# A change to a kernel

A Trainium2 kernel in raw Bass for eight cores. Each change is traced through the code before it is run; then its result is given, and at the end why.

## The inputs

The reference program's inputs, by name, type and shape, before any split over the cores:

~~~text
x: float32 [8, 256, 128]
ctx_512: float32 [8, 1601, 64]
L0_xattn_Wq: float32 [128, 128]
L0_xattn_bq: float32 [128]
L0_xattn_Wk: float32 [64, 128]
L0_xattn_bk: float32 [128]
L0_xattn_Wv: float32 [64, 128]
L0_xattn_bv: float32 [128]
L0_xattn_Wo: float32 [128, 128]
L0_xattn_bo: float32 [128]
L0_ffn_gamma1: float32 [128]
L0_ffn_Wq: float32 [128, 128]
L0_ffn_bq: float32 [128]
L0_ffn_Wdown: float32 [128, 64]
L0_ffn_bdown: float32 [64]
L0_ffn_Wup: float32 [64, 256]
L0_ffn_bup: float32 [256]
L0_ffn_Wo: float32 [128, 128]
L0_ffn_bo: float32 [128]
L0_ffn_gamma2: float32 [128]
L0_ffn_Wg: float32 [128, 8]
L0_ffn_bg: float32 [8]
L0_ffn_We: float32 [8, 128, 128]
L1_xattn_Wq: float32 [128, 1024]
L1_xattn_Wk: float32 [64, 1024]
L1_xattn_Wv: float32 [64, 1024]
L1_xattn_Wo: float32 [1024, 128]
L1_xattn_bo: float32 [128]
L1_ffn_w1: float32 [512, 128]
L1_ffn_conv_w: float32 [512, 1, 3]
L1_ffn_conv_b: float32 [512]
L1_ffn_w2: float32 [128, 512]
L2_xattn_Wq: float32 [128, 128]
L2_xattn_bq: float32 [128]
L2_xattn_Wk: float32 [64, 128]
L2_xattn_bk: float32 [128]
L2_xattn_Wv: float32 [64, 128]
L2_xattn_bv: float32 [128]
L2_ffn_macro_w: float32 [128, 4]
L2_ffn_micro_w: float32 [4, 128, 2]
L2_ffn_gate_w: float32 [8, 128, 256]
L2_ffn_up_w: float32 [8, 128, 256]
L2_ffn_down_w: float32 [8, 256, 128]
L3_xattn_Wq: float32 [128, 128]
L3_xattn_Wkv: float32 [256, 64]
L3_xattn_Wo: float32 [128, 128]
L3_ffn_gate_w: float32 [32, 128]
L3_ffn_gate_bias: float32 [32]
L3_ffn_w_gate: float32 [32, 64, 128]
L3_ffn_w_up: float32 [32, 64, 128]
L3_ffn_w_down: float32 [32, 128, 64]
L3_ffn_sh_gate: float32 [128, 128]
L3_ffn_sh_up: float32 [128, 128]
L3_ffn_sh_down: float32 [128, 128]
~~~

## The kernel

This version passes the check below. Parts that the changes do not touch are left out, as marked.

~~~python
import math
from contextlib import ExitStack
import concourse.bass as bass
from concourse import mybir
F32 = mybir.dt.float32
F16 = mybir.dt.float16
BF16 = mybir.dt.bfloat16
ALU = mybir.AluOpType
ACT = mybir.ActivationFunctionType
AX = mybir.AxisListType
P = 128
CORES = 8
B, S, D, DC, LK = 1, 256, 128, 64, 1601
NT = B * S // P
QT = S // P
# ... lines 16 to 39 left out
        first = last = None
        for k, handle in enumerate(sorted(taken, key=lambda h: h.num)):
            first = handle.num if k == 0 or handle.num != last + 1 else first
            last = handle.num
            runs[first] = last
        for first, last in runs.items():
            nc.gpsimd.sem_clear(range(first, last + 1))
        nc.all_engine_barrier()
    def sem(n):
        handle = stack.enter_context(nc.semaphore(f"{name}_{n}"))
        taken.append(handle)
        return handle
    runs = {}
    stack.callback(clear)
    return sem
class Weights:
    def __init__(self, nc, stack, name, sources, views, room):
        self.tile, self.loads, self.each, start = {}, [], {}, 0
        self.nc, self.stack, self.name, self.sources = nc, stack, name, sources
        self.arrived = stack.enter_context(nc.semaphore(f"{name}_weights"))
        for n, src in sources.items():
            shape, parts = views.get(n, (src.shape, [tuple(slice(None) for _ in src.shape)]))
            words = math.prod(shape[1:])
            tile = room[0:shape[0], start:start + words]
            self.tile[n] = tile if len(shape) == 2 else tile.rearrange("p (a b) -> p a b", a=shape[1])
            self.loads += [(self.tile[n][part], src) for part in parts]
            start += words
        self.all = 16 * len(self.loads)
    def tiles(self, *names):
        return [self.tile[n] for n in names]
    def load_each(self, sp, *names):
        for n in names:
            self.each[n] = self.stack.enter_context(self.nc.semaphore(f"{self.name}_{n}_here"))
            sp.dma_start(self.tile[n], self.sources[n]).then_inc(self.each[n], 16)
    def load_part(self, sp, n, key, part):
        self.each[key] = self.stack.enter_context(self.nc.semaphore(f"{self.name}_{key}_here"))
        sp.dma_start(self.tile[n][:, part, :], self.sources[n][:, part, :]).then_inc(self.each[key], 16)
    def load(self, sp):
        for dst, src in self.loads:
# ... lines 79 to 87 stand in the diff
        self.nc, self.g, self.stats, self.xn = nc, g, sb("stats", [P, NT, 6]), sb("xn", [P, NT, D])
        self.stats_done, self.moments_done, self.std_done = sem("stats_done"), sem("moments_done"), sem("std_done")
        self.rstd_done, self.xn_done, self.turned, self.xnT_done = sem("rstd_done"), sem("xn_done"), sem("xn_turned"), sem("xnT_done")
    def by_vector(self, dve):
        nc, g, stats = self.nc, self.g, self.stats
        for t in range(NT):
            nc.vector.bn_stats(stats[:, t, :], g.x[:, t, :]).then_inc(self.stats_done, 1)
        for t in range(NT):
            dve.wait_ge(self.stats_done, t + 1)
            nc.vector.bn_aggr(g.mv[:, t, :], stats[:, t, :]).then_inc(self.moments_done, 1)
        dve.wait_ge(self.std_done, 1)
        nc.vector.reciprocal(g.rstd[:, :], g.std[:, :]).then_inc(self.rstd_done, 1)
        dve.wait_ge(self.rstd_done, 1)
        for t in range(NT):
            nc.vector.tensor_scalar(self.xn[:, t, :], g.x[:, t, :], g.mv[:, t, 0:1], g.rstd[:, t:t + 1], ALU.subtract, ALU.mult).then_inc(self.xn_done, 1)
    def root(self, act):
        nc, g = self.nc, self.g
        act.wait_ge(self.moments_done, NT)
        nc.scalar.activation(g.std[:, :], g.mv[:, :, 1], ACT.Sqrt, bias=g.cols[:, 0:1]).then_inc(self.std_done, 1)
    def turn(self, pe, bank):
        for t in range(NT):
            pe.wait_ge(self.xn_done, t + 1)
            self.nc.tensor.transpose(bank[:, t * P:(t + 1) * P], self.xn[:, t, :], self.g.ident[:, :]).then_inc(self.turned, 1)
    def turned_out(self, act, bank):
        act.wait_ge(self.turned, NT)
        self.nc.scalar.activation(self.g.xnT[:, 0, :], bank[:, 0:S], ACT.Copy).then_inc(self.xnT_done, 1)
class ExpertSplit:
    PARTS, RAW, MOST = 4, 3, 5
    def __init__(self, nc, g, stack, sem, name, w):
        self.nc = nc
        self.raw = [stack.enter_context(nc.sbuf_tensor(f"{name}_raw_w{k}", [P, self.MOST, P], F32)) for k in range(self.RAW)]
        self.jobs = []
        for parts, n in zip([*g.experts["w16"], [g.experts["sel"]]], ("wg", "wu", "wd", "sel")):
            rows_, chunks = w[n].shape[0], w[n].shape[1]
            for k in range(self.PARTS):
                self.jobs.append((w[n], rows_, slice(k * chunks // self.PARTS, (k + 1) * chunks // self.PARTS), parts))
# ... lines 124 to 149 left out
        before = [k for k in range(job) if len(self.jobs[k][3]) == 2]
# ... lines 151 to 158 left out
def small_attention(nc, g, name, w, ahead, scale, experts, first=None):
    H, DH, HG, W = 16, 8, 4, 32
    G, HV, MROW = H // HG, DH + 1, 0
    N = HG * P
    SB, MB, PB = 2, 3, 4
# ... lines 164 to 167 left out
    WIDTHS = [(0, 512), (512, 512), (1024, 512), (1536, LK - 1536)]
    TAIL = len(WIDTHS) - 1
    with ExitStack() as c:
        sem = semaphores(nc, c, name)
        sb = lambda n, s, d=F32: c.enter_context(nc.sbuf_tensor(f"{name}_{n}", s, d))
        pb = lambda n, s: c.enter_context(nc.psum_tensor(f"{name}_{n}", s, F32))
# ... lines 174 to 187 left out
        warm = sb("warm", [P, 1])
        split = ExpertSplit(nc, g, c, sem, name, experts)
        stage = sb("stage", [DC, LK]) if first else None
        ps_s, ps_m = [pb(f"ps_s{i}", [P, 2 * N]) for i in range(SB)], [pb(f"ps_m{i}", [P, 512]) for i in range(MB)]
        ps_o = pb("ps_o", [P, P])
# ... lines 193 to 213 left out
        timed += [(head - 3, dict(kind="Q1", g=0)), (head - 2.9, dict(kind="QD", g=0))]
# ... lines 215 to 225 left out
        for u in range(G * QT):
# ... lines 227 to 229 left out
            q2 = dict(kind="Q2", **f)
# ... lines 231 to 233 left out
            for i, (j, k) in enumerate(pieces):
                timed.append((window + i * KT / len(pieces), dict(kind="M", j=j, piece=k, first=i == 0, **f)))
# ... lines 236 to 246 left out
        incs = {"S": dict(qk=1, ex=1), "PV": dict(pv=1), "M": dict(mm=1, mr=1), "MF": dict(nm=1), "K": {}, "K0": {}, "KD": {}, "KW": {}, "WS": {}, "V": {}, "QA": {},
                "Q1": dict(mj=1, mf=1), "QD": {}, "Q2": dict(mj=1, mf=1),
                "A": dict(ac=1), "TA": {}, "T": dict(mj=1, mf=1, rc=1), "W": dict(mj=1, mf=1), "O": dict(mj=1, mf=1), "B": {}, "E": {}}
        plan = Plan(timed, incs, dict(qk=0, ex=0, pv=PB, mm=0, mr=0, nm=0, mj=0, mf=1, ac=0, rc=0))
        sides = {(op["kind"], op["u"]): op for op in plan.steps if op["kind"] == "Q2"}
        turns = [op for op in plan.steps if op["kind"] in ("S", "K", "V", "QA")]
        for i, op in enumerate(turns):
            op["slot"], op["prior"] = ps_s[i % SB], turns[i - SB] if i >= SB else None
# ... lines 255 to 266 left out
        lent = [op for op in plan.steps if op["kind"] in ("M", "Q1", "Q2", "T", "W", "O")]
        for i, op in enumerate(lent):
            op["bank"], op["before"] = ps_m[i % MB], lent[i - MB] if i >= MB else None
        turn_bank = ps_m[MB - 1]
        def bank_free(engine, op):
            before = op["before"]
            if before and before["kind"] == "M":
# ... lines 274 to 298 left out
        def _(pe):
# ... lines 300 to 317 left out
            def keep_busy(times, bank=ps_m[1]):
                for k in range(times):
                    nc.tensor.matmul(bank[:, 0:P], g.ones[:, :], g.ones[:, :], start=True, stop=True)
# ... lines 321 to 326 left out
            def turn_back(op, bank, groups):
                taken = g.ident[:, :].rearrange("p (h r) -> p h r", r=W)[:, :, 0:HV]
                for gg in groups:
                    r = nc.tensor.matmul(bank[:, gg * HG * HV:(gg + 1) * HG * HV].rearrange("p (h d) -> p h d", d=HV),
                                         acc[:, gg, op["q"] * P:(op["q"] + 1) * P], taken, start=True, stop=True)
                return r
            def emit(op):
# ... lines 334 to 344 left out
                elif k == "PV":
# ... lines 346 to 353 left out
                    for i, t in enumerate(CHUNKS[op["chunk"]]):
                        n = rows(t)
                        for j in range(HG):
                            h0 = (op["g"] * HG + j) * HV
                            r = nc.tensor.matmul(ps_o[W * j:W * j + HV, 0:P], v[0:n, t, h0:h0 + HV],
                                                 prob[0:n, m % PB, i * N + j * P:i * N + (j + 1) * P], start=t == 0, stop=t == KT - 1)
                    r.then_inc(pv, 1)
                elif k == "M":
# ... lines 362 to 372 left out
                    bank, (k0, n) = op["bank"], WIDTHS[op["piece"]]
                    if op["u"] == 0 and op["piece"] == 0:
                        keep_busy(1, bank)
                    for i in range(HG if op["piece"] == TAIL else 1):
                        r = nc.tensor.matmul(bank[:, i * n:(i + 1) * n], q16[:, op["g"], op["j"] + i, op["q"] * P:(op["q"] + 1) * P],
# ... lines 378 to 400 left out
                elif k == "TA":
                    bank_free(pe, op["last"])
                    pe.wait_ge(ac, (G - 1) * QT)
                    turn_back(op, op["last"]["bank"], range(G - 1))
                elif k in ("Q1", "Q2", "T", "W", "O"):
                    bank_free(pe, op)
                    pe.wait_ge(mf, at(op, "mf", 1))
                    if k == "Q1":
# ... lines 409 to 411 left out
                        r = nc.tensor.matmul(op["bank"][:, 0:S], wq[:, op["g"], :], g.xnT[:, 0, :], start=True, stop=True)
                    elif k == "Q2":
                        pe.wait_ge(nm, at(op, "nm"))
                        for j in range(HG):
                            r = nc.tensor.matmul(op["bank"][MROW:MROW + 1, j * P:(j + 1) * P], negm[:, op["par"], j:j + 1], g.ident16[:, :], start=True, stop=True)
                    elif k == "T":
                        pe.wait_ge(ac, op["u"] + 1)
                        r = turn_back(op, op["bank"], range(G) if op["u"] < G * QT - 1 else [G - 1])
                    elif k == "W":
                        r = nc.tensor.transpose(op["bank"][:, 0:P], on[:, op["q"], :], g.ident[:, :])
                    elif k == "O":
                        weights_here(pe, "wo")
                        r = nc.tensor.matmul(op["bank"][:, 0:D], onT[:, op["q"] * P:(op["q"] + 1) * P], wo[:, :], start=True, stop=True)
# ... lines 425 to 427 left out
        def _(act):
            if first:
# ... lines 430 to 432 left out
                nc.scalar.activation(warm[:, :], g.ones[:, 0:1], ACT.Sqrt)
# ... lines 434 to 469 left out
            def emit(op):
                k = op["kind"]
                if k == "S":
# ... lines 473 to 476 left out
                    nc.scalar.activation(prob[0:n, m % PB, 0:width], op["slot"][0:n, 0:width], ACT.Exp).then_inc(ex, 1)
# ... lines 478 to 492 left out
                elif k == "Q1":
                    act.wait_ge(mj, at(op, "mj"))
                    nc.scalar.activation(qneg[:, :], op["bank"][:, 0:S], ACT.Identity, bias=bqn[:, 0:1], scale=g.cols[:, 9:10]).then_inc(qx, 1)
                    nc.scalar.activation(qf[:, 0, :], op["bank"][:, 0:S], ACT.Identity, bias=bqs[:, 0:1], scale=g.cols[:, 1:2]).then_inc(mf, 1)
                elif k == "QA":
                    nc.scalar.activation(warm[:, :], g.cols[:, 0:1], ACT.Exp)
# ... lines 499 to 502 left out
                elif k == "Q2":
                    act.wait_ge(mj, at(op, "mj"))
                    nc.scalar.activation(q16[MROW:MROW + 1, op["g"], :, op["q"] * P:(op["q"] + 1) * P],
                                         op["bank"][MROW:MROW + 1, 0:N].rearrange("p (j q) -> p j q", j=HG), ACT.Copy).then_inc(mf, 1)
                elif k == "E":
                    split.round(act, op["job"])
                elif k == "A":
                    act.wait_ge(pv, at(op, "pv"))
                    nc.scalar.activation(acc[:, op["g"], op["q"] * P:(op["q"] + 1) * P], ps_o[:, 0:P], ACT.Copy).then_inc(ac, 1)
                    if op["u"] == G * QT - 1:
                        root_ready(nc, g)
                elif k == "W":
                    act.wait_ge(mj, at(op, "mj"))
                    nc.scalar.activation(onT[:, op["q"] * P:(op["q"] + 1) * P], op["bank"][:, 0:P], ACT.Copy).then_inc(mf, 1)
            plan.run(emit)
        @block.vector
        def _(dve):
            dve.sem_inc(mf, 1)
            nc.vector.memset(ps_o[:, :], 0.0).then_inc(out_zeroed, 1)
            if first:
                nc.vector.memset(g.ones[:, :], 1.0).then_inc(ones_made, 1)
# ... lines 524 to 556 left out
            def emit(op):
                k = op["kind"]
                if k == "M":
# ... lines 560 to 562 left out
                    bank, n = op["bank"], WIDTHS[op["piece"]][1]
                    if op["piece"] == TAIL:
                        nc.vector.reduce_max(mx[:, op["par"], :, TAIL], bank[:, 0:HG * n].rearrange("p (j n) -> p j n", n=n), AX.X).then_inc(mr, 1)
                    else:
                        nc.vector.reduce_max(mx[:, op["par"], op["j"], op["piece"]:op["piece"] + 1], bank[:, 0:n], AX.X).then_inc(mr, 1)
# ... lines 568 to 573 left out
                elif k == "MF":
                    dve.wait_ge(mr, at(op, "mr"))
                    if op["u"] >= 2:
                        dve.wait_ge(mj, at(sides["Q2", op["u"] - 2], "mj"))
# ... lines 578 to 582 left out
                elif k == "T":
                    dve.wait_ge(mj, at(op, "mj"))
                    heads = op["bank"][:, 0:H * HV].rearrange("p (h r) -> p h r", r=HV)
# ... lines 586 to 589 left out
                elif k == "O":
# ... lines 591 to 593 left out
                    nc.vector.tensor_tensor(g.x[:, op["q"], :], op["bank"][:, 0:D], g.x[:, op["q"], :], ALU.add).then_inc(mf, 1)
# ... lines 595 to 640 left out
                elif k == "E":
                    split.rest(pool, op["job"])
            plan.run(emit)
def wide_attention(nc, g, name, w, ahead, H, HG, DH, scale, combined, biased):
    G = H // HG
    C1 = DC + 1
    N = HG * S
    PAIR = 2 // HG
    PB, SB, MB = 8, 3, 3
    POOLED = 9
    SV = KT - POOLED + 1
    total = B * G
    with ExitStack() as c:
        sem = semaphores(nc, c, name)
        sb = lambda n, s, d=F32: c.enter_context(nc.sbuf_tensor(f"{name}_{n}", s, d))
        pb = lambda n, s: c.enter_context(nc.psum_tensor(f"{name}_{n}", s, F32))
        wq, wk, wv, bo = w.tiles("wq", "wk", "wv", "bo")
        wo = w.tile["wo"] if combined else None
        bq = w.tile["bq"] if biased else None
        wqk = sb("wqk", [P, H, P])
        bqk = sb("bqk", [1, P]) if biased else None
        wvo = sb("wvo", [P, G, D])
        k_a, k_b, v = g.ctx_a, g.ctx_b, g.ctx_v
        q_a, q_b = sb("q_a", [P, 4, N], F16), sb("q_b", [C1, 4, N], F16)
        mx, negm = sb("mx", [P, QT, HG, NP_]), sb("negm", [P, QT, HG], F16)
        prob = sb("prob", [P, PB, N])
        sum_p, sum_v = sb("sum_p", [P, 2, N]), sb("sum_v", [P, 2, N])
        acc = sb("acc", [P, S])
        warm = sb("warm", [P, 1])
        norm = LayerNorm(nc, g, c, sem, name)
        xbo, rec2 = sb("xbo", [P, S]), sb("rec2", [P, QT])
        ps_s, ps_m = [pb(f"ps_s{i}", [P, 512]) for i in range(SB)], [pb(f"ps_m{i}", [P, 512]) for i in range(MB)]
        ps_o, ps_w = pb("ps_o", [P, 512]), pb("ps_w", [P, 512])
        qk, ex, pv, mm, mr, nm = sem("scores"), sem("exped"), sem("pv"), sem("maxmm"), sem("maxed"), sem("negmax")
        mj, mf, qc = sem("side"), sem("side_free"), sem("q_cast")
# ... lines 676 to 682 stand in the diff
            window = base - KT - LEAD
            f = dict(s=s, g=s % G, par=s % 2, par4=s % 4)
            q1, q2 = dict(kind="Q1", **f), dict(kind="Q2", **f)
            timed += [(window - 4.5, dict(kind="F", **f)), (window - 4, q1), (window - 3, dict(kind="Q1D", **f)), (base - LEAD - 0.1, dict(kind="MF", **f)), (base - LEAD + 0.2, q2)]
            pieces = [(j, q, k) for j in range(HG) for k in range(NP_) for q in range(QT)]
            for i, (j, q, k) in enumerate(pieces):
                timed.append((window + i * KT / len(pieces), dict(kind="M", j=j, q=q, piece=k, first=i == 0, queries=q1, **f)))
            for t in range(KT):
                timed.append((base + t - 3, dict(kind="S", t=t, queries=q2, **f)))
                behind = t + 1 if PAIR == 2 and t % 2 == 0 and t < KT - 1 else t
                timed.append((base + behind + 0.4 + 0.01 * (t % 2), dict(kind="PV", t=t, **f)))
            timed += [(base + KT - 0.4, dict(kind="A", **f)), (base + KT + 1.9, dict(kind="C", **f)),
                      (base + KT + 7.6, dict(kind="N", **f)), (base + KT + 8.9, dict(kind="ND", **f))]
        timed += [(KT * total + 11, dict(kind="O", **f)), (KT * total + 12, dict(kind="OD", **f))]
        assert total == 1 and G == 1
        incs = {"S": dict(qk=1, ex=1), "PV": dict(pv=1), "M": dict(mm=1, mr=1), "MF": dict(nm=1),
                "Q1": dict(mj=1, mf=1, qc=1), "Q1D": {}, "Q2": dict(mj=1, mf=1), "A": dict(ac=1),
                "N": dict(mj=1, mf=1), "ND": {}, "C": {}, "O": dict(mj=1, mf=1), "OD": {}, "F": dict(mj=1, mf=1)}
        plan = Plan(timed, incs, dict(qk=0, ex=SB, pv=PB, mm=0, mr=MB, nm=0, mj=0, mf=1, qc=0, ac=0))
        bo_mm, bo_added, ps_x = sem("bias_made"), sem("bias_added"), ps_m[MB - 1]
        ps_out = ps_s[0:QT]
        block = c.enter_context(nc.Block())
        @block.sync
        def _(sp):
            ahead.load(sp)
        @block.tensor
        def _(pe):
            pe.sem_inc(pv, PB)
# ... lines 711 to 718 stand in the diff
                        pe.wait_ge(mf, at(op["queries"], "mf"))
                    pe.wait_ge(ex, at(op, "ex", SB))
                    bank = ps_s[(op["count"]["qk"] - 1) % SB]
                    nc.tensor.matmul(bank[0:n, 0:N], k_a[:, t * P:t * P + n], q_a[:, op["par4"], :], start=True, stop=False)
                    nc.tensor.matmul(bank[0:n, 0:N], k_b[0:C1, t * P:t * P + n], q_b[:, op["par4"], :],
                                     start=False, stop=True).then_inc(qk, 1)
                elif k == "PV":
                    t, n = op["t"], rows(op["t"])
                    m = op["count"]["pv"] - PB - 1
                    if t == 0 and op["count"]["ac"] > 0:
                        pe.wait_ge(ac, at(op, "ac"))
                    pe.wait_ge(ex, at(op, "pv", PB - SB))
                    for j in range(HG):
                        r0 = DC * (t % 2 if PAIR == 2 else j)
                        r = nc.tensor.matmul(ps_o[r0:r0 + DC, 0:S], v[0:n, t, :],
                                             prob[0:n, m % PB, j * S:(j + 1) * S], start=t < PAIR, stop=t >= KT - PAIR)
                    r.then_inc(pv, 1)
                elif k == "M":
                    if op["first"]:
                        pe.wait_ge(mf, at(op["queries"], "mf"))
                    pe.wait_ge(mr, at(op, "mr", MB))
                    k0, n = PIECES[op["piece"]]
                    q0 = op["j"] * S + op["q"] * P
                    r0 = DC * (op["q"] % 2)
                    nc.tensor.matmul(ps_m[(op["count"]["mm"] - 1) % MB][:, 0:n], q_a[r0:r0 + DC, op["par4"], q0:q0 + P],
                                     g.ctx_hi[r0:r0 + DC, k0:k0 + n], start=True, stop=True).then_inc(mm, 1)
                elif k in ("F", "Q1", "Q2", "N", "O"):
                    pe.wait_ge(mf, at(op, "mf", 1))
                    if k == "F":
                        for j in range(HG):
                            h = op["g"] * HG + j
                            r = nc.tensor.matmul(ps_w[:, j * DC:(j + 1) * DC], wq[:, h, :], wk[:, h, :], start=True, stop=True)
                            if combined:
                                r = nc.tensor.matmul(ps_w[0:DC, 2 * DC + j * D:2 * DC + (j + 1) * D], wv[:, h, :], wo[:, h, :], start=True, stop=True)
                        if biased:
                            r = nc.tensor.matmul(ps_w[0:1, 2 * DC:3 * DC], bq[:, :], wk[:, 0, :], start=True, stop=True)
                    elif k == "Q1":
                        pe.wait_ge(norm.xnT_done, 1)
                        for j in range(HG):
                            if biased:
                                nc.tensor.matmul(ps_w[:, j * S:(j + 1) * S], bqk[:, :], g.ones2[0:1, :], start=True, stop=False)
                            r = nc.tensor.matmul(ps_w[:, j * S:(j + 1) * S], wqk[:, op["g"] * HG + j, :], g.xnT[:, 0, :],
                                                 start=not biased, stop=True)
                    elif k == "Q2":
                        pe.wait_ge(nm, at(op, "nm"))
                        for j in range(HG):
                            for q in range(QT):
                                c0 = j * S + q * P
                                r = nc.tensor.matmul(ps_w[DC:C1, c0:c0 + P], negm[:, q, j:j + 1], g.ident16[:, :], start=True, stop=True)
                    elif k == "N":
                        pe.wait_ge(sv, op["s"] * SV + 2 * SV)
                        for q in range(QT):
                            r = nc.tensor.matmul(ps_w[:, q:q + 1], sum_v[:, op["par"], q * P:(q + 1) * P], g.ones[:, 0:1], start=True, stop=True)
                    elif k == "O":
                        pe.wait_ge(ac, at(op, "ac"))
                        for q in range(QT):
# ... lines 775 to 781 stand in the diff
            plan.run(emit)
        @block.scalar
# ... lines 784 to 790 stand in the diff
            def emit(op):
                k = op["kind"]
                if k == "S":
                    t, n = op["t"], rows(op["t"])
                    act.wait_ge(qk, at(op, "qk"))
                    act.wait_ge(pv, at(op, "qk"))
                    st = op["s"]
                    if t >= PB:
                        act.wait_ge(sp_, st * POOLED + (POOLED + t - PB + 1))
                    elif t + KT - PB < POOLED:
                        act.wait_ge(sp_, st * POOLED + (t + KT - PB + 1))
                    else:
                        act.wait_ge(sv, st * SV + (t + KT - PB - POOLED + 1))
                    m = op["count"]["qk"] - 1
                    nc.scalar.activation(prob[0:n, m % PB, :], ps_s[m % SB][0:n, 0:N], ACT.Exp).then_inc(ex, 1)
                elif k == "F":
                    act.wait_ge(mj, at(op, "mj"))
                    if combined:
                        for j in range(HG):
                            nc.scalar.activation(wvo[j * DC:j * DC + DC, op["g"], :], ps_w[0:DC, 2 * DC + j * D:2 * DC + (j + 1) * D], ACT.Copy)
                    if biased:
                        nc.scalar.activation(bqk[:, :].rearrange("p (k c) -> p k c", k=2), ps_w[0:1, None, 2 * DC:3 * DC].broadcast_to([1, 2, DC]),
                                             ACT.Copy, scale=scale)
                    heads = slice(op["g"] * HG, (op["g"] + 1) * HG)
                    nc.scalar.activation(wqk[:, heads, :].rearrange("p h (k c) -> p h k c", k=2),
                                         ps_w[:, 0:HG * DC].rearrange("p (h c) -> p h c", h=HG)[:, :, None, :].broadcast_to([P, HG, 2, DC]),
                                         ACT.Copy, scale=scale).then_inc(mf, 1)
                    norm.turned_out(act, ps_o)
# ... lines 819 to 824 stand in the diff
                elif k == "A":
                    act.wait_ge(pv, at(op, "pv"))
                    nc.scalar.activation(acc[:, :], ps_o[:, 0:S], ACT.Copy).then_inc(ac, 1)
            plan.run(emit)
            root_ready(nc, g)
        @block.vector
        def _(dve):
            dve.sem_inc(mr, MB)
# ... lines 833 to 840 stand in the diff
                    t, n = op["t"], rows(op["t"])
                    m = op["count"]["pv"] - PB - 1
                    dve.wait_ge(ex, at(op, "pv", PB - SB))
                    dst = sum_v[0:n, op["par"], :]
                    if t == POOLED + 1:
                        nc.vector.tensor_tensor(dst, prob[:, (m - 1) % PB, :], prob[:, m % PB, :], ALU.add).then_inc(sv, 2)
                    else:
                        dve.wait_ge(sv, op["s"] * SV + (t - POOLED + SV))
                        nc.vector.tensor_tensor(dst, dst, prob[0:n, m % PB, :], ALU.add).then_inc(sv, 1)
                elif k == "C":
                    dve.wait_ge(sp_, op["s"] * POOLED + 2 * POOLED)
                    dve.wait_ge(sv, op["s"] * SV + 2 * SV - 1)
                    dst = sum_v[:, op["par"], :]
                    nc.vector.tensor_tensor(dst, dst, sum_p[:, op["par"], :], ALU.add).then_inc(sv, 1)
                elif k == "M":
                    if op["first"] and op["count"]["nm"] > 0:
                        dve.wait_ge(nm, at(op, "nm"))
                    dve.wait_ge(mm, at(op, "mm"))
                    n = PIECES[op["piece"]][1]
                    nc.vector.reduce_max(mx[:, op["q"], op["j"], op["piece"]:op["piece"] + 1],
                                         ps_m[(op["count"]["mm"] - 1) % MB][:, 0:n], AX.X).then_inc(mr, 1)
                elif k == "MF":
                    dve.wait_ge(mr, at(op, "mr"))
                    nc.vector.tensor_reduce(negm[:, :, :], mx[:, :, :, :], AX.X, ALU.max, negate=True).then_inc(nm, 1)
                elif k == "Q1D":
# ... lines 866 to 871 stand in the diff
                elif k == "OD":
                    dve.wait_ge(mj, at(op, "mj"))
                    dve.wait_ge(mf, at(op, "mf", 1))
                    for q in range(QT):
                        r = nc.vector.scalar_tensor_tensor(g.x[:, q, :], ps_out[q][:, 0:D], rec2[:, q:q + 1], xbo[:, q * D:(q + 1) * D],
                                                           ALU.mult, ALU.add)
                    r.then_inc(mf, 1)
            plan.run(emit)
        @block.gpsimd
        def _(pool):
            pool.sem_inc(sp_, POOLED)
            def emit(op):
                if op["kind"] == "PV" and 0 < op["t"] < POOLED:
                    m = op["count"]["pv"] - PB - 1
                    pool.wait_ge(ex, at(op, "pv", PB - SB))
                    dst = sum_p[:, op["par"], :]
                    if op["t"] == 1:
                        if op["s"] >= 2:
                            pool.wait_ge(sv, op["s"] * SV)
                        nc.gpsimd.tensor_tensor(dst, prob[:, (m - 1) % PB, :], prob[:, m % PB, :], ALU.add).then_inc(sp_, 2)
                    else:
                        pool.wait_ge(sp_, op["s"] * POOLED + (op["t"] + POOLED))
                        nc.gpsimd.tensor_tensor(dst, dst, prob[:, m % PB, :], ALU.add).then_inc(sp_, 1)
            plan.run(emit)
def folded_attention(nc, g, name, w, ahead, scale):
    H, HG = 16, 2
    G = H // HG
    C1 = DC + 1
    N = HG * S
    SB, MB, PB = 2, 2, 6
    CHUNKS = [list(range(2 * c, min(2 * c + 2, KT))) for c in range(-(-KT // 2))]
    NCH = len(CHUNKS)
    SUMS = NCH
    with ExitStack() as c:
        sem = semaphores(nc, c, name)
        sb = lambda n, s, d=F32: c.enter_context(nc.sbuf_tensor(f"{name}_{n}", s, d))
        pb = lambda n, s: c.enter_context(nc.psum_tensor(f"{name}_{n}", s, F32))
# ... lines 909 to 916 left out
        warm = sb("warm", [P, 1])
        ps_s, ps_m = [pb(f"ps_s{i}", [P, 2 * N]) for i in range(SB)], [pb(f"ps_m{i}", [P, 512]) for i in range(MB)]
        ps_o, ps_w = pb("ps_o", [P, 512]), pb("ps_w", [P, 512])
# ... lines 920 to 926 left out
        for s in range(G):
# ... lines 928 to 930 left out
            q1, q2 = dict(kind="Q1", **f), dict(kind="Q2", **f)
            timed += [(window - 3, q1), (window - 2.9, dict(kind="Q1D", **f)), (base - LEAD - 0.1, dict(kind="MF", **f)), (base - LEAD + 0.2, q2)]
            pieces = [(j, q, k) for j in range(HG) for k in range(NP_) for q in range(QT)]
            for i, (j, q, k) in enumerate(pieces):
                timed.append((window + i * KT / len(pieces), dict(kind="M", j=j, q=q, piece=k, first=i == 0, queries=q1, **f)))
# ... lines 936 to 940 left out
        incs = {"H": {}, "S": dict(qk=1, ex=1), "PV": dict(pv=1), "M": dict(mm=1, mr=1), "MF": dict(nm=1),
                "Q1": dict(mj=1, mf=1, qc=1), "Q1D": {}, "Q2": dict(mj=1, mf=1), "A": dict(ac=1),
                "N": dict(mj=1, mf=1), "O": dict(mj=1, mf=1, xs=QT * HG)}
        plan = Plan(timed, incs, dict(qk=0, ex=SB, pv=PB, mm=0, mr=MB, nm=0, mj=0, mf=1, qc=0, ac=0, xs=0))
# ... lines 945 to 953 left out
        def _(pe):
            pe.sem_inc(pv, PB)
            def keep_busy():
                nc.tensor.matmul(ps_s[1][:, 0:512], g.ctx_a[:, 0:P], g.ctx_a[:, 0:512], start=True, stop=True)
            for k in range(4):
                keep_busy()
            for t in range(NT):
                pe.wait_ge(xn_done, t + 1)
                nc.tensor.transpose(ps_o[:, t * P:(t + 1) * P], xn[:, t, :], g.ident[:, :]).then_inc(turned, 1)
            def emit(op):
                k = op["kind"]
                if k == "S":
# ... lines 966 to 968 left out
                    slot = ps_s[(op["count"]["qk"] - 1) % SB]
                    for i, t in enumerate(CHUNKS[op["chunk"]]):
                        n, bank = rows(t), slice(i * N, (i + 1) * N)
                        nc.tensor.matmul(slot[0:n, bank], g.ctx_a[:, t * P:t * P + n], q_a[:, op["par4"], :], start=True, stop=False)
                        r = nc.tensor.matmul(slot[0:n, bank], g.ctx_b[0:C1, t * P:t * P + n], q_b[:, op["par4"], :], start=False, stop=True)
                    r.then_inc(qk, 1)
                elif k == "PV":
# ... lines 976 to 979 left out
                    for i, t in enumerate(CHUNKS[op["chunk"]]):
                        n = rows(t)
                        for j in range(HG):
                            r = nc.tensor.matmul(ps_o[DC * j:DC * j + DC, 0:S], g.ctx_v[0:n, t, :],
                                                 prob[0:n, m % PB, i * N + j * S:i * N + (j + 1) * S], start=t == 0, stop=t == KT - 1)
                    r.then_inc(pv, 1)
                elif k == "M":
                    if op["first"]:
                        pe.wait_ge(qc, at(op["queries"], "qc"))
                    pe.wait_ge(mr, at(op, "mr", MB))
                    k0, n = PIECES[op["piece"]]
                    q0 = op["j"] * S + op["q"] * P
                    nc.tensor.matmul(ps_m[(op["count"]["mm"] - 1) % MB][:, 0:n], q_a[:, op["par4"], q0:q0 + P],
# ... lines 993 to 995 left out
                elif k in ("Q1", "Q2", "N", "O"):
                    pe.wait_ge(mf, at(op, "mf", 1))
                    if k == "Q1":
# ... lines 999 to 1003 left out
                    elif k == "Q2":
# ... lines 1005 to 1009 left out
                    elif k == "N":
# ... lines 1011 to 1014 left out
                        for q in range(QT):
                            for j in range(HG):
                                c0 = j * S + q * P
                                r = nc.tensor.matmul(ps_w[:, q * HG + j:q * HG + j + 1], total[:, op["par"], c0:c0 + P], g.ones[:, 0:1], start=True, stop=True)
# ... lines 1019 to 1026 left out
        def _(act):
# ... lines 1028 to 1030 left out
            nc.scalar.activation(warm[:, :], g.ones[:, 0:1], ACT.Exp)
            act.wait_ge(turned, NT)
            nc.scalar.activation(g.xnT[:, 0, :], ps_o[:, 0:S], ACT.Copy).then_inc(xnT_done, 1)
            def emit(op):
                k = op["kind"]
                if k == "S":
# ... lines 1037 to 1045 left out
                    nc.scalar.activation(prob[0:n, m % PB, 0:width], ps_s[m % SB][0:n, 0:width], ACT.Exp).then_inc(ex, 1)
                elif k == "Q1":
                    act.wait_ge(mj, at(op, "mj"))
                    nc.scalar.activation(q_a[:, op["par4"], :], ps_w[:, 0:N], ACT.Copy).then_inc(qc, 1)
                elif k == "Q2":
                    act.wait_ge(mj, at(op, "mj"))
                    nc.scalar.activation(q_b[DC:C1, op["par4"], :], ps_w[DC:C1, 0:N], ACT.Copy).then_inc(mf, 1)
                elif k == "A":
# ... lines 1054 to 1056 left out
                    nc.scalar.activation(acc[:, op["par"], :], ps_o[:, 0:S], ACT.Copy).then_inc(ac, 1)
# ... lines 1058 to 1064 left out
        def _(dve):
            dve.sem_inc(mr, MB)
# ... lines 1067 to 1080 left out
            def emit(op):
                k = op["kind"]
                if k == "M":
# ... lines 1084 to 1087 left out
                    nc.vector.reduce_max(mx[:, op["q"], op["j"], op["piece"]:op["piece"] + 1],
                                         ps_m[(op["count"]["mm"] - 1) % MB][:, 0:n], AX.X).then_inc(mr, 1)
# ... lines 1090 to 1151 left out
def head_mix_ffn(nc, g, name, w, ahead, next_scale):
# ... lines 1153 to 1155 left out
    with ExitStack() as c:
        sem = semaphores(nc, c, name)
        sb = lambda n, s, d=F32: c.enter_context(nc.sbuf_tensor(f"{name}_{n}", s, d))
        pb = lambda n, s, d=F32: c.enter_context(nc.psum_tensor(f"{name}_{n}", s, d))
# ... lines 1160 to 1173 left out
        ps_t, ps_q, ps_u, ps_y = ([pb(f"ps_{n}{k}", [P, 512]) for k in range(2)] for n in "tquy")
        att = lambda t: ps_u[t][:, D:3 * D]
        o_raw = lambda t: ps_u[t][:, D:2 * D]
# ... lines 1177 to 1206 left out
        def _(pe):
            pe.wait_ge(w.arrived, w.all)
            nc.tensor.matmul(ps_q[0][:, 0:2 * D], wdT[:, :], wup[:, :], start=True, stop=True).then_inc(folded, 1)
            nc.tensor.matmul(ps_q[1][:, 0:C3], g.ones[0:1, :], brow[:, :], start=True, stop=False)
# ... lines 1211 to 1232 left out
            def outputs(t):
                pe.wait_ge(o_done, t + 1)
                nc.tensor.transpose(ps_u[t][:, 0:P], o[:, t, :], g.ident[:, :]).then_inc(o_turned, 1)
                nc.tensor.matmul(ps_y[t][:, 0:D], g.ones[0:1, :], bo[:, :], start=True, stop=False)
# ... lines 1237 to 1239 left out
                nc.tensor.transpose(ps_u[t][:, 0:P], z2[:, t, :], g.ident[:, :]).then_inc(z2_turned, 1)
# ... lines 1241 to 1253 left out
        def _(act):
# ... lines 1255 to 1262 left out
            def exponents(t):
                act.wait_ge(centred, t + 1)
                nc.scalar.activation(eatt[:, t, :], att(t), ACT.Exp, scale=DH ** -0.5).then_inc(exp_done, 1)
                nc.scalar.activation(e_here(t), att(t)[:, POOLED[t] * H:], ACT.Exp, scale=DH ** -0.5).then_inc(exp_done, 1)
# ... lines 1267 to 1280 left out
            def turned_out(t):
                act.wait_ge(o_turned, t + 1)
                nc.scalar.activation(oT[:, t, :], ps_u[t][:, 0:P], ACT.Copy).then_inc(oT_done, 1)
# ... lines 1284 to 1297 left out
            nc.scalar.activation(z2T[:, 0, :], ps_u[0][:, 0:P], ACT.Copy, scale=gamma2[:, 0:1]).then_inc(z2T_done, 1)
# ... lines 1299 to 1301 left out
            for t in range(NT):
                act.wait_ge(ntop_done, t + 1)
                nc.scalar.activation(eg[:, t, :], lraw[:, t, :], ACT.Exp, bias=ntop[:, t:t + 1], accum_out=gsum[:, t:t + 1]).then_inc(eg_done, 1)
# ... lines 1305 to 1322 left out
        def _(dve):
# ... lines 1324 to 1397 left out
            nc.vector.tensor_scalar(z2T[:, 1, :], ps_u[1][:, 0:P], gamma2[:, 0:1], None, ALU.mult).then_inc(z2T_done, 1)
# ... lines 1399 to 1420 left out
def conv_ffn(nc, g, name, w, ahead):
    F = 512
    FC = F // P
    HF = FC // 2
    with ExitStack() as c:
        sem = semaphores(nc, c, name)
        sb = lambda n, s, d=F32: c.enter_context(nc.sbuf_tensor(f"{name}_{n}", s, d))
        pb = lambda n, s, d=F32: c.enter_context(nc.psum_tensor(f"{name}_{n}", s, d))
        wt = w.tiles("w1", "w2")
        convw, convb = w.tiles("convw", "convb")
        stats, sized = sb("stats", [P, NT, 6]), sb("sized", [P, F])
        wa = [sb(f"wa{k}", [P, F]) for k in range(2)]
        wb = [sb(f"wb{k}", [P, F], BF16) for k in range(2)]
        wsum, wmean, wscale = sb("wsum", [P, 2]), sb("wmean", [P, 2]), sb("wscale", [P, 2])
        z, za, zi = sb("z", [P, QT, D]), sb("za", [P, QT, D]), sb("zi", [P, QT, D], BF16)
        amax, inv, scl, diag = sb("amax", [P, QT]), sb("inv", [P, QT]), sb("scl", [P, QT]), sb("diag", [P, QT, P])
        xiT, invb = sb("xiT", [P, S], BF16), sb("invb", [P, S])
        hd, y0, y1 = sb("hd", [P, FC, S + 2]), sb("y0", [P, FC, S]), sb("y1", [P, FC, S])
        y2, hs = sb("y2", [P, FC, S]), sb("hs", [P, FC, S])
        part, amax2, inv2, scl2, back2 = (sb("part", [P, 2, QT]), sb("amax2", [P, QT]), sb("inv2", [P, QT]), sb("scl2", [P, QT]),
                                          sb("back2", [P, QT]))
        ha, hi, hiT = sb("ha", [P, QT, 2, HF * P]), sb("hi", [P, QT, F], BF16), sb("hiT", [P, QT, FC, P], BF16)
        identb = sb("identb", [P, P], BF16)
        ps_b, ps_h, ps_u, ps_y = pb("ps_b", [P, 512]), pb("ps_h", [P, 1024]), pb("ps_u", [P, 1024]), pb("ps_y", [P, 512])
        ps_v = [pb(f"ps_v{q}", [P, 1024], BF16) for q in range(QT)]
        ps_t, ps_d = ps_v[0], (ps_y, ps_b)
        stats_done, moments_done, std_done, rstd_done = sem("stats_done"), sem("moments_done"), sem("std_done"), sem("rstd_done")
        sized_up, mean_mm, means_done, tern = sem("sized_up"), sem("mean_mm"), sem("means_done"), [sem(f"ternary{k}") for k in range(2)]
        identb_done, quant_step, diag_done, zi_done = sem("identb_done"), sem("quant_step"), sem("diag_done"), sem("zi_done")
        turned, xiT_done, invb_done, up, deq_done = sem("turned"), sem("xiT_done"), sem("invb_done"), sem("up"), sem("deq_done")
        convw_done = sem("convw_done")
        middle, first_tap, last_tap, shaped, back = sem("middle"), sem("first_tap"), sem("last_tap"), sem("shaped"), sem("back")
        parts, quant2_step, hi_done, turned2, hiT_done = sem("parts"), sem("quant2_step"), sem("hi_done"), sem("turned2"), sem("hiT_done")
        down, added = sem("down"), sem("added")
        block = c.enter_context(nc.Block())
        @block.sync
        def _(sp):
# ... lines 1458 to 1467 stand in the diff
                r = nc.tensor.transpose(ps_t[:, q * P:(q + 1) * P], zi[:, q, :], identb[:, :])
            r.then_inc(turned, 1)
            pe.wait_ge(diag_done, QT)
            for q in range(QT):
                r = nc.tensor.matmul(ps_b[:, q * P:(q + 1) * P], g.ones[:, :], diag[:, q, :], start=True, stop=True)
            r.then_inc(turned, 1)
            pe.wait_ge(xiT_done, 1)
            pe.wait_ge(tern[0], 3)
            for f in range(FC):
                nc.tensor.matmul(ps_h[:, f * S:(f + 1) * S], wb[0][:, f * P:(f + 1) * P], xiT[:, :], start=True, stop=True).then_inc(up, 1)
            fill_pause(nc, g, ps_u, 16)
            for f in range(FC):
                pe.wait_ge(shaped, f + 1)
                for q in range(QT):
                    c0 = f // HF * 512 + q * HF * P + f % HF * P
                    r = nc.tensor.transpose(ps_u[:, c0:c0 + P], hs[:, f, q * P:(q + 1) * P], g.ident[:, :])
                r.then_inc(back, 1)
            pe.wait_ge(invb_done, 1)
            fill_pause(nc, g, ps_b, 12)
            for q in range(QT):
                pe.wait_ge(hi_done, q + 1)
                for f in range(FC):
                    r = nc.tensor.transpose(ps_v[q][:, f * P:(f + 1) * P], hi[:, q, f * P:(f + 1) * P], identb[:, :])
                r.then_inc(turned2, 1)
            pe.wait_ge(tern[1], 3)
            for q in range(QT):
                pe.wait_ge(hiT_done, q + 1)
                for f in range(FC):
                    r = nc.tensor.matmul(ps_d[q][:, 0:D], hiT[:, q, f, :], wb[1][:, f * D:(f + 1) * D], start=f == 0, stop=f == FC - 1)
                r.then_inc(down, 1)
        @block.scalar
        def _(act):
            def magnitudes(k):
                act.wait_ge(w.arrived, w.all)
                if k == 1:
# ... lines 1503 to 1523 left out
            nc.scalar.activation(hiT[:, 0, :, :].rearrange("p f s -> p (f s)"), ps_v[0][:, 0:F], ACT.Copy).then_inc(hiT_done, 1)
            act.wait_ge(turned2, 2)
            nc.scalar.activation(hiT[:, 1, :, :].rearrange("p f s -> p (f s)"), ps_v[1][:, 0:F], ACT.Copy).then_inc(hiT_done, 1)
            root_ready(nc, g)
        @block.vector
        def _(dve):
# ... lines 1530 to 1570 left out
            nc.vector.tensor_scalar(wmean[:, :], ps_y[:, 0:2], 1.0 / (F * D), 1e-5, ALU.mult, ALU.max).then_inc(means_done, 1)
# ... lines 1572 to 1593 left out
            for k in range(2):
                dve.wait_ge(back, HF * (k + 1))
                nc.vector.tensor_reduce(part[:, k, :], ps_u[:, k * 512:(k + 1) * 512].rearrange("p (q f) -> p q f", q=QT), AX.X, ALU.max,
# ... lines 1597 to 1600 left out
            src = ps_u[:, :].rearrange("p (k q f) -> p q k f", k=2, q=QT)
# ... lines 1602 to 1614 left out
def expert_ffn(nc, g, name, w, ahead, NF, FE, shared, routing, beside):
# ... lines 1616 to 1623 left out
    with ExitStack() as c:
        sem = semaphores(nc, c, name)
        sb = lambda n, s, d=F32: c.enter_context(nc.sbuf_tensor(f"{name}_{n}", s, d))
        pb = lambda n, s, d=F32: c.enter_context(nc.psum_tensor(f"{name}_{n}", s, d))
# ... lines 1628 to 1636 left out
        warm = sb("warm", [P, 1])
        norm = LayerNorm(nc, g, c, sem, name)
        ps_g, ps_u, ps_c = ([pb(f"ps_{n}{k}", [P, 512]) for k in range(2)] for n in "guc")
        ps_o, ps_l, ps_k = pb("ps_o", [P, 512]), pb("ps_l", [P, 512]), ps_c[1]
# ... lines 1641 to 1651 left out
        def _(pe):
            pe.sem_inc(down, HB)
            def products(bank, weights, cc, parts, first, last):
                for k, (a, b) in enumerate(((0, 0), (1, 0), (0, 1))):
                    r = nc.tensor.matmul(bank, weights[a][:, cc, :], parts[b], start=first and k == 0, stop=last and k == 2)
                return r
            def gate_up(n):
# ... lines 1659 to 1661 left out
                products(ps_u[n % 2][:, 0:S], w16[1], n, z, True, True).then_inc(ins, 1)
            norm.turn(pe, ps_o)
# ... lines 1664 to 1678 left out
            for slot in range(NC + LAG):
# ... lines 1680 to 1687 left out
                if 0 <= m < NC:
                    pe.wait_ge(split, m + 3)
                    products(ps_o[:, 0:S], w16[2], m, [h1[:, m % HB, :], h2[:, m % HB, :]], m == 0, m == NC - 1).then_inc(down, 1)
            pe.wait_ge(o_out, 1)
            for q in range(QT):
                r = nc.tensor.transpose(ps_o[:, q * P:(q + 1) * P], oT[:, q * P:(q + 1) * P], g.ident[:, :])
            r.then_inc(o_turned, 1)
        @block.scalar
        def _(act):
# ... lines 1697 to 1701 left out
            nc.scalar.activation(warm[:, :], g.ones[:, 0:1], ACT.Sigmoid)
            norm.turned_out(act, ps_o)
# ... lines 1704 to 1724 left out
            nc.scalar.activation(oT[:, :], ps_o[:, 0:S], ACT.Copy, scale=1 / WS).then_inc(o_out, 1)
# ... lines 1726 to 1735 left out
        def _(dve):
# ... lines 1737 to 1740 left out
            def gated():
# ... lines 1742 to 1744 left out
                nc.vector.tensor_tensor(su[:, n, :], sg[:, n % 2, :], ps_u[n % 2][:, 0:S], ALU.mult).then_inc(su_done, 1)
# ... lines 1746 to 1767 left out
            xb = g.xb[:, 0, :]
            nc.vector.tensor_tensor(xb, ps_o[:, 0:S], xb, ALU.add).then_inc(added, 1)
# ... lines 1770 to 1848 left out
def network(nc, a, out):
    with ExitStack() as c:
# ... lines 1851 to 1853 left out
        g.xb = g.x[:, :, :].rearrange("p (b q) d -> p b (q d)", q=QT)
# ... lines 1855 to 1857 left out
        g.ident, g.ones = sb("ident", [P, P]), sb("ones", [P, P])
# ... lines 1859 to 1901 left out
def laid_out(inputs):
# ... lines 1903 to 1981 left out
    a["f3.before"] = np.broadcast_to(np.tril(np.ones((8, 8), np.float32), -1), (P, 8, 8))
# ... lines 1983 to 1991 left out
        for core in range(CORES):
# ... lines 1993 to 2002 left out
~~~

## The check

Each version is built for the chip and then run in the instruction-level simulator with its race detector on. The run must end, and the outputs must be finite and agree with the reference within bounds. A version can fail by a data race, a semaphore race, a deadlock, NaN or inf, wrong values, a read of memory that it has not written, or a refusal by the build. The simulator fills memory that was never written with NaN and refuses most reads of bytes that still belong to an earlier tile.

## Change 1, to the kernel above

~~~diff
--- before.py
+++ after.py
@@ -79,9 +79,9 @@
             sp.dma_start(dst, src).then_inc(self.arrived, 16)
 def root_ready(nc, g):
     nc.scalar.activation(g.root[:, :], g.cols[:, 0:1], ACT.Sqrt)
-def fill_pause(nc, g, bank, n):
+def fill_pause(nc, g, bank, n, columns=P):
     for _ in range(n):
-        nc.tensor.matmul(bank[:, 0:P], g.ones[:, :], g.ones[:, :], start=True, stop=True)
+        nc.tensor.matmul(bank[:, 0:columns], g.ones[:, :], g.ones[:, 0:columns], start=True, stop=True)
 class LayerNorm:
     def __init__(self, nc, g, stack, sem, name):
         sb = lambda n, s: stack.enter_context(nc.sbuf_tensor(f"{name}_{n}", s, F32))
@@ -676,7 +676,6 @@
         ac = sem("acc_out")
         sp_, sv = sem("sum_pool"), sem("sum_vector")
         LEAD = 8
-        PAUSE = {"F": 4, "Q1": 4, "Q2": 3}
         timed = []
         for s in range(total):
             base = KT * s
@@ -711,8 +710,10 @@
             pe.wait_ge(w.arrived, w.all)
             def emit(op):
                 k = op["kind"]
-                if k in PAUSE or k == "M":
-                    fill_pause(nc, g, ps_s[0], PAUSE.get(k, 4 if op.get("first") else 1))
+                if k == "M":
+                    fill_pause(nc, g, ps_s[0], 4 if op["first"] else 1, P // 2)
+                elif k == "Q2":
+                    fill_pause(nc, g, ps_s[0], 3)
                 if k == "S":
                     t, n = op["t"], rows(op["t"])
                     if t == 0:
@@ -775,7 +776,9 @@
                             r = nc.tensor.matmul(ps_out[q][:, 0:D], acc[:, q * P:(q + 1) * P], wvo[:, 0, :], start=True, stop=True)
                     r.then_inc(mj, 1)
                     if k == "F":
+                        fill_pause(nc, g, ps_s[0], 2)
                         norm.turn(pe, ps_o)
+                    elif k == "Q1":
                         for q in range(QT):
                             r = nc.tensor.matmul(ps_x[:, q * D:(q + 1) * D], g.ones[0:1, :], bo[:, :], start=True, stop=True)
                         r.then_inc(bo_mm, 1)
@@ -784,7 +787,6 @@
         def _(act):
             act.sem_inc(ex, SB)
             norm.root(act)
-            nc.scalar.activation(warm[:, :], g.ones[:, 0:1], ACT.Exp)
             if not combined:
                 act.wait_ge(w.arrived, w.all)
                 nc.scalar.activation(wvo[:, 0, :], wv[:, 0, :], ACT.Copy)
@@ -819,6 +821,7 @@
                 elif k == "Q1":
                     act.wait_ge(mj, at(op, "mj"))
                     nc.scalar.activation(q_a[:, op["par4"], :], ps_w[:, 0:N], ACT.Copy).then_inc(qc, 1)
+                    nc.scalar.activation(warm[:, :], g.ones[:, 0:1], ACT.Exp)
                 elif k == "Q2":
                     act.wait_ge(mj, at(op, "mj"))
                     nc.scalar.activation(q_b[DC:C1, op["par4"], :], ps_w[DC:C1, 0:N], ACT.Copy).then_inc(mf, 1)
@@ -833,8 +836,6 @@
             dve.sem_inc(mf, 1)
             dve.sem_inc(sv, SV)
             norm.by_vector(dve)
-            dve.wait_ge(bo_mm, 1)
-            nc.vector.tensor_tensor(xbo[:, :], ps_x[:, 0:S], g.xb[:, 0, :], ALU.add).then_inc(bo_added, 1)
             def emit(op):
                 k = op["kind"]
                 if k == "PV" and op["t"] > POOLED:
@@ -866,6 +867,8 @@
                     dve.wait_ge(qc, at(op, "qc"))
                     nc.vector.scalar_tensor_tensor(q_b[0:DC, op["par4"], :], q_a[0:DC, op["par4"], :], g.cols[0:DC, 5:6],
                                                    ps_w[0:DC, 0:N], ALU.mult, ALU.add).then_inc(mf, 1)
+                    dve.wait_ge(bo_mm, 1)
+                    nc.vector.tensor_tensor(xbo[:, :], ps_x[:, 0:S], g.xb[:, 0, :], ALU.add).then_inc(bo_added, 1)
                 elif k == "ND":
                     dve.wait_ge(mj, at(op, "mj"))
                     nc.vector.reciprocal(rec2[:, :], ps_w[:, 0:QT]).then_inc(mf, 1)
@@ -1458,10 +1461,10 @@
             ahead.load(sp)
         @block.tensor
         def _(pe):
-            fill_pause(nc, g, ps_u, 8)
+            fill_pause(nc, g, ps_u, 3)
             pe.wait_ge(sized_up, 2)
             nc.tensor.matmul(ps_y[:, 0:2], g.ones[:, :], wsum[:, :], start=True, stop=True).then_inc(mean_mm, 1)
-            fill_pause(nc, g, ps_u, 10)
+            fill_pause(nc, g, ps_u, 2)
             pe.wait_ge(identb_done, 1)
             pe.wait_ge(zi_done, 1)
             for q in range(QT):
~~~

### Trace

1. The diff, hunk by hunk.
 - `fill_pause` gains `columns=P`; it sets the output width and the width of the `g.ones` moving operand.
 - `PAUSE` is removed from `wide_attention`.
 - PE `emit`: fills on `ps_s[0]` remain before M (now 64 columns) and Q2; those in front of F and Q1 go.
 - PE, after `r.then_inc(mj, 1)`: F gets two fills, then `norm.turn`; the `bo` matmuls into `ps_x` with `bo_mm` move from F to Q1.
 - ACT: the Exp warm-up leaves the start.
 - ACT: the warm-up returns after Q1's cast to `q_a`, writing `warm`.
 - DVE: the wait on `bo_mm` and the `xbo` add with `bo_added` leave the place after `norm.by_vector`.
 - DVE: both return in Q1D, behind the `q_b` operation that increments `mf`.
 - `conv_ffn`: fills on `ps_u` go from 8 and 10 to 3 and 2.

2. Fill operands. With `columns=P // 2`, the output is `bank[:, 0:64]`, the stationary operand `g.ones[:, :]` is 128 by 128, and the moving operand is `g.ones[:, 0:64]`. Output is 128 partitions by 64 fp32, 256 bytes, inside one bank. Existing callers keep 128 columns. This closes on shapes.

3. Fills against the scores. Could a fill overwrite `ps_s[0]` while ACT reads a score? `assert total == 1 and G == 1` leaves only `s = 0`. KT is 13 for 1601 rows, and LEAD is 8, so `window` is 0 - 13 - 8 = -21. F stands at -25.5, Q1 at -25, the M pieces from -21 to below -8, Q2 at -7.8, and the first S at 0 + 0 - 3 = -3. Every fill therefore precedes the first S on PE's queue, going by the times given to the plan. The Trainium skill's page on the TensorEngine says that matmuls start and complete in program order, so the first S, with `start=True`, overwrites the fill. Exp waits on `qk`, and `ps_out` uses these banks only at O. This closes.

4. Counter convention, needed for the waits below. `m = op["count"]["pv"] - PB - 1` gives slot 0 for the first PV, so a count includes the operation's own increment. The PE wait `at(op, "pv", PB - SB)` then gives 9 - 5 = 4 for the first PV, which is SB = 3 initial credits plus one Exp. Thus `at(op, name, lag)` is the count minus the lag. For F, `at(op, "mf", 1)` is 2 - 1 = 1, met by `dve.sem_inc(mf, 1)`; Q1 needs 2, from ACT in F; after Q1 the count is 3.

5. Can Q1D's new wait deadlock? DVE waits on `bo_mm`, which PE increments behind Q1's `r.then_inc(mj, 1)`. Q1 needs `mf >= 2` and `norm.xnT_done >= 1`, both from ACT in F, whose `norm.turned_out` waits on `turned`. PE raises that in F through `norm.turn`, which waits on `xn_done` from `norm.by_vector`, now ahead of everything else on DVE. No part of the chain waits for Q1D. This closes without a cycle.

6. Who protects the `ps_x` bank? `ps_x` is `ps_m[MB - 1]` with MB = 3, so it is `ps_m[2]`. Q1 writes columns 0:256 of it, and DVE now reads them by `nc.vector.tensor_tensor(xbo[:, :], ps_x[:, 0:S], ...)`. M writes `ps_m[(op["count"]["mm"] - 1) % MB]`:
 - M number 1: mm = 1, bank 0; wait `mr >= 4 - 3 = 1`.
 - M number 2: mm = 2, bank 1; wait `mr >= 2`.
 - M number 3: mm = 3, bank 2, which is `ps_x`; wait `mr >= 6 - 3 = 3`.
 - M number 4: bank 0; wait `mr >= 4`, the first real `reduce_max`.
 
 `dve.sem_inc(mr, MB)` gives 3 at the very start of the DVE block, so M number 3 passes its `mr` wait without any reduction. QT is 2 and 1601 columns exceed what two 512-column pieces hold, so at least three M pieces exist.

7. Does the first M's other wait close this? It is `pe.wait_ge(mf, at(op["queries"], "mf"))`, which is `mf >= 3`. The increment to 3 hangs on Q1D's `scalar_tensor_tensor(q_b[0:DC, ...])`. In the version before, the `xbo` add came earlier on DVE, ahead of the whole `emit` loop, so that strict FIFO queue put the add before the increment. Now the order on DVE is the `q_b` operation with `mf`, then `wait_ge(bo_mm, 1)`, then the add. Reaching `mf = 3` says nothing about the add.

8. Could `bo_added` close it? The add does `then_inc(bo_added, 1)`. The M branch on PE is printed whole: the `mf` wait, the `mr` wait and the matmul. The diff supplies the start of the PE `emit`, with no such wait. The four fills before the first M and one before each later M only take time; they write `ps_s[0]` and order nothing with DVE. The first PE wait that implies the add is M number 4's `mr >= 4`, whose `reduce_max` follows Q1D on DVE; that is one operation too late.

9. The consequence. After `mf = 3`, PE may issue M numbers 1, 2 and 3 while DVE has yet to read, or is reading, `ps_m[2]`. M number 3 writes columns 0:n of the same bank and of all 128 partitions. It is a write after a read with no path between them. The Trainium skill's page on PSUM says that a TensorE write and a VectorE read on one bank and quadrant at once raise an error and spoil the read. If the write came first, `xbo` would take scores in place of the bias, but the missing order is present on every schedule.

10. Remaining places. The Exp moved on ACT reads `g.ones` and writes `warm`, which no printed line of this function reads; `norm.root` uses Sqrt before it and F and Q1 use Copy, which the ScalarE page calls filler in every table set. `xbo` is first read in OD, behind OD's waits on `mj` and on the `mf` that ND's later DVE operation raises, and `g.x` is changed there behind the same waits, after the add. Removing the early add takes no other wait with it. In `conv_ffn`, fewer fills on `ps_u` remove no increment; the later transposes into `ps_u` write what DVE reads after `back`, so no read relied on a fill.

11. Weighing: operands, the fills, the deadlock question and `conv_ffn` close. The one fault is the third M's write to `ps_m[2]` against the moved `xbo` read, unordered on every schedule because `mf` now precedes the add and `mr` starts with three credits. The race detector should meet it before any wrong value reaches the comparison. The forecast is a data race on that PSUM bank.

Verdict before the run: it fails with a data race (chance of passing: 5 in 100).

### Result

The version failed with a data race.

~~~text
PsumBankConflict: PSUM bank conflict (core 0): PE WRITE(a2_ps_m2) and the earlier DVE READ(a2_ps_m2) both use PSUM bank 5, partitions 0-31, and nothing orders them: the earlier instruction is DVE instruction #463 and engine PE is only synchronized with DVE instructions through #462.
Prior Instruction I-4654 : DVE TensorTensor wait:S[a2_bias_made]>=1 out=[dt.float32@a2_xbo_set:[[256, 128], [1, 256]]] in=[dt.float32@a2_ps_m2_set:[[512, 128], [1, 256]], dt.float32@x_sb_set:[[256, 128], [1, 256]]] op=AluOpType.add  update:S[a2_bias_added]++1
Current Instruction I-4466 :  PE Matmult wait:S[a2_maxed]>=3 out=[dt.float32@a2_ps_m2_set:[[512, 128], [1, 400]]] in=[dt.float16@ctx_hi_set+401:[[1601, 64], [1, 400]], dt.float16@a2_q_a_set:[[1024, 64], [1, 128]]] start_tensor_calc=True stop_tensor_calc=True tile_size=(64, 128) tile_position=(0, 0)  update:S[a2_maxmm]++1
~~~

## Trying a fix

Steps 6 to 8 found this fault. The prior instruction, DVE #463, is the moved `xbo` add; the current one is M number 3, with `a2_maxed` >= 3, writing bank 5. PE knows DVE only through #462, the `q_b` operation. M number 3 must wait for `bo_added`.

~~~diff
--- before.py
+++ after.py
@@ -738,4 +738,6 @@
                     if op["first"]:
                         pe.wait_ge(mf, at(op["queries"], "mf"))
+                    if op["count"]["mm"] == MB:
+                        pe.wait_ge(bo_added, 1)
                     pe.wait_ge(mr, at(op, "mr", MB))
                     k0, n = PIECES[op["piece"]]
~~~

`mm` is 3 at M number 3, the first to write `ps_m[2]`, so the wait puts the add's read before that write, and later writes follow on PE's queue. The add needs only `bo_mm`, which PE raises in Q1, ahead of every M, so no cycle forms. `bo_added` gains exactly one count. Banks 0 and 1 need no such wait. The remaining risk is a second fault in the moved warm-up or the fills, which looks small. Chance of passing: 90 in 100.

The patched version passed the check.

The run confirms the forecast in the simulator; no chip run of the patched version is shown. The patch cures the fault and gives up only the overlap of M number 3, and of PE work queued behind it, with the add. Placing the add before the `q_b` operation would also order them, but would put the increment of `mf`, and so Q1D's release of the first M, behind the add; that was not run. "The add needs only `bo_mm`" holds for its own wait: on DVE's queue it also stands behind the `q_b` operation and that operation's wait for `qc`, which ACT raises in Q1 without waiting for any M, so there is still no cycle. "The first to write `ps_m[2]`" holds only among M pieces: Q1's `bo` products write it earlier.

## Why change 1 failed

The deciding rule is the Trainium skill's PSUM page: two engines on one bank and quadrant must be ordered. It records an error and wrong reads for a TensorE write against a VectorE read, so on a chip the add could read wrong data if the two overlap; no chip run is shown.

In the passing kernel the add stood before the DVE `emit` loop, ahead of the `mf` increment for which the first M waits, so that wait covered it.

The trace in hindsight. The trace's forecast was right. Steps 6 to 8 decided it: they count the initial credits down to the bank and compare the add's place with that of the `mf` increment.

Step 2's "Existing callers keep 128 columns" holds only for calls that pass no `columns`; the M call, which had 128, now passes `P // 2`, 64. Step 5 is false in "ahead of everything else on DVE": three `dve.sem_inc` calls precede `norm.by_vector`. Neither touches the finding.

Step 10's words on `conv_ffn`, "no read relied on a fill", rest partly on left-out DVE lines. The patched version keeps those fewer fills and the moved Exp, and passes, which settles both for the simulator.

To carry over. When a use of a borrowed buffer, here a read of a PSUM bank, moves behind the increment that releases the buffer's next users, check which wait of the writer still covers it, counting any initial credits of its semaphore down to the exact buffer.
